# Attention phase: order of the unit steps, and where the Pool engine splits the output projection weight

A Trainium2 kernel in raw Bass, reviewed for correctness before it was run.

## The reference

~~~python
import numpy as np
import jax
import jax.numpy as jnp
def _softmax(x, axis=-1):
    return jax.nn.softmax(x, axis=axis)
def _gelu(x):
    return jax.nn.gelu(x, approximate=True)
def _silu(x):
    return jax.nn.silu(x)
def _sigmoid(x):
    return jax.nn.sigmoid(x)
def _layernorm(x, axis=-1, eps=1e-05):
    m = jnp.mean(x, axis=axis, keepdims=True)
    v = jnp.var(x, axis=axis, keepdims=True)
    return (x - m) / jnp.sqrt(v + eps)
def _scatter_add(tgt, idx, src, axis=0):
    return tgt.at[idx].add(src)
def _segment_sum(src, seg, n):
    return jax.ops.segment_sum(src, seg, n)
kernel_name = 'mk_macaron_d1_jaxref_r8_0c277a'
def setup_inputs(seed: int=0):
    np.random.seed(seed)
    _w = jnp.asarray
    def _L0_attn_setup():
        import jax, jax.numpy as jnp
        import numpy as np
        DIM_HEAD = 128
        HEADS = 16
        SCALE = DIM_HEAD ** (-0.5)
        def rotate_half(t):
            x1, x2 = jnp.split(t, 2, axis=-1)
            return jnp.concatenate((-x2, x1), axis=-1)
        def apply_rope(pos, t):
            return t * jnp.cos(pos) + rotate_half(t) * jnp.sin(pos)
        key = jax.random.key(seed)
        k0, k1, k2, k3 = jax.random.split(key, 4)
        b, n, dim = (2, 256, 256)
        inner = HEADS * DIM_HEAD
        return {'x': jax.random.normal(k0, (b, n, dim), jnp.float32), 'Wq': jax.random.normal(k1, (dim, inner), jnp.float32) * 0.02, 'Wkv': jax.random.normal(k2, (dim, 2 * DIM_HEAD), jnp.float32) * 0.02, 'Wout': jax.random.normal(k3, (inner, dim), jnp.float32) * 0.02}
    _L0_attn_in = _L0_attn_setup()
    def _L0_ffn_setup():
        import jax, jax.numpy as jnp
        import numpy as np
        B, S, H = (2, 256, 256)
        E, K, F = (32, 4, 176)
        FS = 704
        EPS = 1e-06
        CAP = 128
        key = jax.random.key(seed)
        ks = jax.random.split(key, 10)
        s = 0.02
        return {'hidden_states': jax.random.normal(ks[0], (B, S, H), jnp.float32), 'w_norm': 1.0 + 0.02 * jax.random.normal(ks[1], (H,), jnp.float32), 'w_router': s * jax.random.normal(ks[2], (H, E), jnp.float32), 'w_gate': s * jax.random.normal(ks[3], (E, H, F), jnp.float32), 'w_up': s * jax.random.normal(ks[4], (E, H, F), jnp.float32), 'w_down': s * jax.random.normal(ks[5], (E, F, H), jnp.float32), 'sw_gate': s * jax.random.normal(ks[6], (H, FS), jnp.float32), 'sw_up': s * jax.random.normal(ks[7], (H, FS), jnp.float32), 'sw_down': s * jax.random.normal(ks[8], (FS, H), jnp.float32), 'w_shared_gate': s * jax.random.normal(ks[9], (H, 1), jnp.float32)}
    _L0_ffn_in = _L0_ffn_setup()
    _d = {'L0_attn_x': _L0_attn_in['x'], 'L0_attn_Wq': _L0_attn_in['Wq'], 'L0_attn_Wkv': _L0_attn_in['Wkv'], 'L0_attn_Wout': _L0_attn_in['Wout'], 'L0_ffn_w_norm': _L0_ffn_in['w_norm'], 'L0_ffn_w_router': _L0_ffn_in['w_router'], 'L0_ffn_w_gate': _L0_ffn_in['w_gate'], 'L0_ffn_w_up': _L0_ffn_in['w_up'], 'L0_ffn_w_down': _L0_ffn_in['w_down'], 'L0_ffn_sw_gate': _L0_ffn_in['sw_gate'], 'L0_ffn_sw_up': _L0_ffn_in['sw_up'], 'L0_ffn_sw_down': _L0_ffn_in['sw_down'], 'L0_ffn_w_shared_gate': _L0_ffn_in['w_shared_gate']}
    _x0 = _d['L0_attn_x']
    _d['L0_attn_x'] = jax.random.normal(jax.random.fold_in(jax.random.key(seed), 1), (2, 1024, 256), dtype=_x0.dtype)
    del _x0
    return _d
def reference(L0_attn_x, L0_attn_Wq, L0_attn_Wkv, L0_attn_Wout, L0_ffn_w_norm, L0_ffn_w_router, L0_ffn_w_gate, L0_ffn_w_up, L0_ffn_w_down, L0_ffn_sw_gate, L0_ffn_sw_up, L0_ffn_sw_down, L0_ffn_w_shared_gate):
    def _L0_attn_ref(x, Wq, Wkv, Wout):
        import jax, jax.numpy as jnp
        import numpy as np
        DIM_HEAD = 128
        HEADS = 16
        SCALE = DIM_HEAD ** (-0.5)
        def rotate_half(t):
            x1, x2 = jnp.split(t, 2, axis=-1)
            return jnp.concatenate((-x2, x1), axis=-1)
        def apply_rope(pos, t):
            return t * jnp.cos(pos) + rotate_half(t) * jnp.sin(pos)
        b, n, dim = x.shape
        q = x @ Wq
        kv = x @ Wkv
        k, v = jnp.split(kv, 2, axis=-1)
        q = q.reshape(b, n, HEADS, DIM_HEAD).transpose(0, 2, 1, 3)
        inv_freq = 1.0 / 10000.0 ** (jnp.arange(0, DIM_HEAD, 2, dtype=jnp.float32) / DIM_HEAD)
        freqs = jnp.arange(n, dtype=jnp.float32)[:, None] * inv_freq[None, :]
        pos = jnp.concatenate((freqs, freqs), axis=-1)
        q = apply_rope(pos, q) * SCALE
        k = apply_rope(pos, k)
        sim = jnp.einsum('bhid,bjd->bhij', q, k)
        causal_mask = jnp.triu(jnp.ones((n, n), dtype=bool), 1)
        neg = -jnp.finfo(sim.dtype).max
        sim = jnp.where(causal_mask, neg, sim)
        sim = sim - jax.lax.stop_gradient(jnp.max(sim, axis=-1, keepdims=True))
        attn = jax.nn.softmax(sim, axis=-1)
        out = jnp.einsum('bhij,bjd->bhid', attn, v)
        out = out.transpose(0, 2, 1, 3).reshape(b, n, HEADS * DIM_HEAD)
        return out @ Wout
    def _L0_ffn_ref(hidden_states, w_norm, w_router, w_gate, w_up, w_down, sw_gate, sw_up, sw_down, w_shared_gate):
        import jax, jax.numpy as jnp
        import numpy as np
        B, S, H = (2, 256, 256)
        E, K, F = (32, 4, 176)
        FS = 704
        EPS = 1e-06
        CAP = 128
        inp = hidden_states
        xf = inp.astype(jnp.float32)
        var = jnp.mean(xf * xf, axis=-1, keepdims=True)
        x = (w_norm * (xf * jax.lax.rsqrt(var + EPS))).astype(inp.dtype)
        Bq, Sq, Hq = x.shape
        x = x.reshape(-1, Hq)
        T = Bq * Sq
        logits = x @ w_router
        probs = jax.nn.softmax(logits.astype(jnp.float32), axis=-1)
        w_topk, sel = jax.lax.top_k(probs, K)
        w_topk = w_topk.astype(x.dtype)
        flat_e = sel.reshape(-1)
        order = jnp.argsort(flat_e)
        sorted_e = flat_e[order]
        counts = jnp.zeros((E,), jnp.int32).at[flat_e].add(1)
        starts = jnp.cumsum(counts) - counts
        pos = jnp.arange(T * K) - starts[sorted_e]
        tok = order // K
        valid = pos < CAP
        dest = jnp.where(valid, pos, CAP)
        buf = jnp.zeros((E, CAP + 1, Hq), x.dtype).at[sorted_e, dest].set(x[tok])
        buf = buf[:, :CAP]
        g = jnp.einsum('ech,ehf->ecf', buf, w_gate)
        u = jnp.einsum('ech,ehf->ecf', buf, w_up)
        y = jnp.einsum('ecf,efh->ech', jax.nn.silu(g) * u, w_down)
        wv = w_topk.reshape(-1)[order] * valid.astype(x.dtype)
        gath = y[sorted_e, jnp.minimum(pos, CAP - 1)]
        out = jnp.zeros((T, Hq), x.dtype).at[tok].add(gath * wv[:, None])
        sh = jax.nn.silu(x @ sw_gate) * (x @ sw_up) @ sw_down
        sh = jax.nn.sigmoid(x @ w_shared_gate) * sh
        out = out + sh
        return inp + out.reshape(Bq, Sq, Hq)
    x = L0_attn_x
    x = x + 0.5 * _L0_ffn_ref(_layernorm(x, axis=-1), L0_ffn_w_norm, L0_ffn_w_router, L0_ffn_w_gate, L0_ffn_w_up, L0_ffn_w_down, L0_ffn_sw_gate, L0_ffn_sw_up, L0_ffn_sw_down, L0_ffn_w_shared_gate)
    x = x + _L0_attn_ref(_layernorm(x, axis=-1), L0_attn_Wq, L0_attn_Wkv, L0_attn_Wout)
    x = x + 0.5 * _L0_ffn_ref(_layernorm(x, axis=-1), L0_ffn_w_norm, L0_ffn_w_router, L0_ffn_w_gate, L0_ffn_w_up, L0_ffn_w_down, L0_ffn_sw_gate, L0_ffn_sw_up, L0_ffn_sw_down, L0_ffn_w_shared_gate)
    return x
_drawn_inputs = setup_inputs
def setup_inputs(seed=0):
    import zlib
    import numpy as np
    out = dict(_drawn_inputs(seed))
    spreads = {}
    factors = {'L0_attn_Wq': 8.0,
     'L0_attn_Wkv': 3.587,
     'L0_attn_Wout': 3.387,
     'L0_ffn_w_norm': 8.0,
     'L0_ffn_w_router': 8.0,
     'L0_ffn_w_gate': 8.0,
     'L0_ffn_w_up': 8.0,
     'L0_ffn_w_down': 8.0,
     'L0_ffn_sw_gate': 6.951,
     'L0_ffn_sw_up': 6.852,
     'L0_ffn_sw_down': 6.84,
     'L0_ffn_w_shared_gate': 8.0}
    for name, (base, spread) in spreads.items():
        noise = np.random.default_rng([zlib.crc32(name.encode()), seed]).standard_normal(out[name].shape)
        drawn = base * np.exp(spread * noise) if base else spread * noise
        out[name] = jnp.asarray(drawn.astype(out[name].dtype))
    for name, factor in factors.items():
        out[name] = (out[name] * factor).astype(out[name].dtype)
    return out
~~~

## The kernel before

This version passed the check below.

Parts that the change does not touch are left out, as marked.

~~~python
from contextlib import ExitStack
import numpy as np
import concourse.bass as bass
from concourse import mybir
F32 = mybir.dt.float32
F32R = mybir.dt.float32r
F16 = mybir.dt.float16
BF16 = mybir.dt.bfloat16
U32 = mybir.dt.uint32
ALU = mybir.AluOpType
ACT = mybir.ActivationFunctionType
AX = mybir.AxisListType.X
P = 128
BATCH, SEQ, D = 2, 1024, 256
NT = BATCH * SEQ // P
DC = D // P
BLK = 4
NB = NT // BLK
SBT = 256
SB = NT * P // SBT
EARLY = 2
PLACES_AT, TABLES_AT = 5, (8, 11)
LAG = 10
E, TOPK, FE, CAP = 32, 4, 176, 128
FH = FE // 2
FS = 704
FT = -(-FS // P)
HEADS, DH = 16, 128
HG = 4
SCALE = DH ** -0.5
QT = SEQ // P
UNITS = QT * HEADS // HG
STEPS = (("turn", 0), ("scores", 0), ("project_queries",), ("project",), ("turn", 1), ("scores", 1), ("turn", 2),
         ("values", 0), ("turn", 3), ("scores", 2), ("turn_queries",), ("scores", 3), ("values", 1))
HALVES = 2
HALF = DH // 2
RING = HG + 2
LN_EPS, RMS_EPS = 1e-5, 1e-6
W_LOADS = 4
MASKED = -3e38
EXP_ZERO = -87.3
FAR = 65536.0
MAGIC = 12582912.0
EG, AS, BS = 16, 8, 16
CONST = {}
_at = 0
for _name, _n in (("ident", P), ("mask", P), ("before", P), ("cos", QT * HALF), ("sin", QT * HALF),
                  ("cos_scaled", QT * HALF),
                  ("own", EG), ("expert", E), ("first_slot", E), ("token", NT)):
    CONST[_name] = (_at, _n)
    _at += _n
CONST_COLS = _at
def constants():
    c = np.zeros((P, CONST_COLS), np.float32)
    def put(name, value):
        at, n = CONST[name]
        c[:, at:at + n] = value
    p = np.arange(P)
    put("ident", np.eye(P))
    put("mask", np.where(p[None, :] > p[:, None], MASKED, 0.0))
    put("before", p[:, None] < p[None, :])
    inv = (1.0 / np.float32(10000.0) ** (np.arange(0, DH, 2, dtype=np.float32) / np.float32(DH))).astype(np.float32)
    pos = (np.arange(SEQ, dtype=np.float32)[:, None] * inv[None, :]).astype(np.float32)
    for name, f, scale in (("cos", np.cos, 1.0), ("sin", np.sin, 1.0), ("cos_scaled", np.cos, SCALE)):
        put(name, (f(pos).astype(np.float32) * np.float32(scale)).reshape(QT, P, HALF).transpose(1, 0, 2).reshape(P, QT * HALF))
    put("own", p[:, None] // AS == np.arange(EG)[None, :])
    put("expert", np.arange(E))
    put("first_slot", np.arange(E) * CAP)
    put("token", p[:, None] + P * np.arange(NT)[None, :])
    return c
def one(i):
    return bass.ds(i, 1)
class Chain:
    def __init__(self, eng, sem):
        self.eng, self.sem, self.base, self.n = eng, sem, 0, 0
    def link(self, ins):
        self.n += 1
        ins.then_inc(self.sem, 1)
        self.eng.wait_ge(self.sem, self.base + self.n)
    def enter(self, i, links):
        self.start, self.links = self.base + self.n, links
        self.base, self.n = self.start + i * links, 0
    def leave(self, iterations):
        assert self.n == self.links, (self.n, self.links)
        self.base, self.n = self.start + iterations * self.links, 0
def split_matmul(nc, out, w, x, start, stop):
    (w_hi, w_lo), (x_hi, x_lo) = w, x
    nc.tensor.matmul(out, w_hi, x_hi, start=start, stop=False)
    nc.tensor.matmul(out, w_hi, x_lo, start=False, stop=False)
    return nc.tensor.matmul(out, w_lo, x_hi, start=False, stop=stop)
def ffn(nc, layer, env):
    ctx = ExitStack()
    def sb(name, shape, dt):
        return ctx.enter_context(nc.sbuf_tensor(f"{name}_{layer}", shape, dt))
    semaphores = []
    def sem(name):
        semaphores.append(nc.alloc_semaphore(name=f"{name}_{layer}"))
        return semaphores[-1]
    with ctx:
        x, const, bank = env["x"], env["const"], env["bank"]
        ident, ones_b, before_b = env["ident"], env["ones_b"], env["before_b"]
        w_norm, w_route = env["w_norm"], env["w_route"]
        xr_dram, y_dram = env["xr_dram"], env["y_dram"]
        dram = env["dram"]
        h = sb("h", [P, NT, D], F32)
        xT = [sb(f"xT{k}", [P, DC, NT * P], F32R) for k in range(2)]
        place = env["place"]
        GU, DOWN = 4 * DC * FE, 8 * D
        xTf = place[:, 2 * GU + DOWN:2 * GU + DOWN + DC * BLK * P].rearrange("p (c t) -> p c t", c=DC)
        xr = [sb(f"xr{k}", [P, BLK, D], F32) for k in range(2)]
        stats = env["stats"]
        mv = sb("mv", [P, NT, 2], F32)
        half_p = sb("half_p", [P, NT], F32)
        ve = sb("ve", [P, NT], F32)
        rstd = sb("rstd", [P, NT], F32)
        shift = sb("shift", [P, NT], F32)
        msq = sb("msq", [P, NT], F32)
        rrms = sb("rrms", [P, NT], F32)
        logitsT = [sb(f"logitsT{k}", [E + 1, BLK * P], F32) for k in range(2)]
        logits = sb("logits", [P, NT, E + 1], F32)
        top = sb("top", [P, NT], F32)
        diff = sb("diff", [P, NT, E], F32)
        key = sb("key", [P, NT, E], F32)
        probs = sb("probs", [P, NT, E], F32)
        sig = sb("sig", [P, NT], F32)
        val8 = sb("val8", [P, NT, 8], F32)
        idx8 = sb("idx8", [P, NT, 8], U32)
        idxf = sb("idxf", [P, NT, TOPK], F32)
        onehot = sb("onehot", [P, NT, TOPK, E], BF16)
        chosen2 = sb("chosen2", [P, NT, 2, E], BF16)
        chosen = sb("chosen", [P, NT, E], BF16)
        den = sb("den", [P, NT], F32)
        wk = sb("wk", [P, NT, TOPK], F32)
        late = diff
        slot = sb("slot", [P, NT, E], F32)
        slotk = sb("slotk", [P, NT, TOPK], F32)
        slotu = sb("slotu", [P, NT * TOPK], U32)
        row_a = probs
        row_ah = sb("row_ah", [P, NT, E], F16)
        row_bh = sb("row_bh", [P, NT, E], F16)
        hot_a = sb("hot_a", [P, NT, EG, AS], F16)
        hot_b = sb("hot_b", [P, BS, NT, EG], F16)
        picked = hot_b[:, :, :, :].rearrange("p b t e -> p (b t e)").bitcast(F32)\
            .rearrange("p (t k e) -> p t k e", t=NT, k=TOPK)
# ... lines 145 to 170 left out
        LAST = FS - (FT - 1) * P
# ... lines 172 to 238 left out
        @block.gpsimd
        def _(pool):
            nc.gpsimd.memset(half_p[:, :], -0.5).then_inc(s["pool_own"], 1)
            for w in (ws_gate, ws_up):
                for k in range(2):
                    nc.gpsimd.memset(w[k][:, :, FS:].bitcast(F32), 0.0).then_inc(s["ws_zero"], 1)
            for k in range(2):
                nc.gpsimd.memset(ws_down[k][:, FT - 1, :].bitcast(F32), 0.0).then_inc(s["ws_zero"], 1)
            pool.wait_ge(s["pool_own"], 1)
            order = [(0, 0), (0, 1), (1, 0), (0, 2), (1, 1), (0, 3), (1, 2), (1, 3)]
            for norm, blk in order:
                b = slice(blk * BLK, (blk + 1) * BLK)
                if norm == 0:
                    pool.wait_ge(s["ve_ready"], blk + 1)
                    nc.gpsimd.tensor_tensor(rstd[:, b], ve[:, b], half_p[:, b], ALU.pow).then_inc(s["rstd_ready"], 1)
                else:
                    pool.wait_ge(s["msq_ready"], blk + 1)
                    nc.gpsimd.tensor_tensor(rrms[:, b], msq[:, b], half_p[:, b], ALU.pow).then_inc(s["rrms_ready"], 1)
            if layer == 0:
                make_tables(nc, pool, env)
            pool.wait_ge(s["ws_in"], 16 * 4)
            parts = ((ws_gate, raw_gate, slice(0, P), slice(0, DC), slice(0, FS)), (ws_up, raw_up, slice(0, P), slice(0, DC), slice(0, FS)),
                     (ws_down, raw_down, slice(0, P), slice(0, FT - 1), slice(0, D)), (ws_down, raw_down, slice(0, LAST), slice(FT - 1, FT), slice(0, D)))
            pool.wait_ge(s["ws_zero"], 6)
            for n, (w, raw, p, c, f) in enumerate(parts):
                if n:
                    pool.wait_ge(s["ws_ready"], n)
                nc.gpsimd.tensor_scalar(w[0][p, c, f], raw[p, c, f], 1.0, 1.0, ALU.mult, ALU.mult).then_inc(s["pool_own"], 1)
                pool.wait_ge(s["pool_own"], n + 2)
                nc.gpsimd.tensor_tensor(w[1][p, c, f], raw[p, c, f], w[0][p, c, f].bitcast(F32), ALU.subtract).then_inc(s["ws_ready"], 1)
            def early_hidden(n):
                pool.wait_ge(s["su_copied"], n + 1)
                nc.gpsimd.tensor_tensor(s_val[n % 2][:, :], s_gate[n % 2][:, :], s_upc[n % 2][:, :], ALU.mult).then_inc(s["s_val_ready"], 1)
                pool.wait_ge(s["s_hi"], n + 1)
                nc.gpsimd.tensor_tensor(s_hid[1][:, n % FT, :], s_val[n % 2][:, :], s_hid[0][:, n % FT, :].bitcast(F32),
                                        ALU.subtract).then_inc(s["s_lo"], 1)
            def early_sum(blk):
                for q in range(SBT // P):
                    t = blk * (SBT // P) + q
                    pool.wait_ge(s["so_copied"], t + 1)
                    nc.gpsimd.tensor_tensor(h[:, t, :], h[:, t, :], s_sum[t % 2][:, :], ALU.add).then_inc(s["so_used"], 1)
            for n in range(EARLY * FT):
                early_hidden(n)
                if n % FT == FT - 1 and n >= FT:
                    early_sum(n // FT - 1)
            early_sum(EARLY - 1)
            for k in range(2):
                pool.wait_ge(xr_saved[k], 16 * NB // 2)
            pool.wait_ge(s["source_ready"], 16 * AS)
            for e in range(E):
                k = e % 4
                if e >= 4:
                    pool.wait_ge(s["xeT_turned"], e - 3)
                nc.gpsimd.indirect_dma_start(xe[k][:, :], None, xr_dram[:, :],
                                             bass.IndirectOffsetOnAxis(source[:, e:e + 1], 0)).then_inc(xe_in[k], 16)
            for k in range(4):
                pool.wait_ge(ye_out[k], 16 * E // 4 + 16)
            pool.wait_ge(s["slots_ready"], 1)
            for t in range(NT):
                k = t % 4
                if t >= 4:
                    pool.wait_ge(s["back_used"], t - 3)
                for j in range(TOPK):
                    n = t * TOPK + j
# ... lines 303 to 306 left out
        def _(act):
# ... lines 308 to 352 left out
            def shared_high(n):
                blk, f = divmod(n, FT)
                act.wait_ge(s["s_val_ready"], n + 1)
                if blk and f < FT - 1:
                    act.wait_ge(s["s_hid_used"], (blk - 1) * (FT - 1) + f + 1)
                elif blk:
# ... lines 359 to 370 left out
            for n in range(EARLY * FT):
                if n + 1 < EARLY * FT:
                    shared_gate(n + 1)
                shared_high(n)
                if n % FT == FT - 1 and n >= FT:
                    early_out(n // FT - 1)
            early_out(EARLY - 1)
# ... lines 378 to 399 left out
        def _(dve):
# ... lines 401 to 422 left out
            def rows(blk):
                dve.wait_ge(s["rrms_ready"], blk + 1)
                if layer == 0 and blk == 0:
                    dve.wait_ge(env["w_in"], 16 * W_LOADS)
                if blk >= 2:
# ... lines 428 to 563 left out
            def close_all():
                nonlocal closed
                first = closed
                while closed < summed and (closed + 1) * TOPK <= n:
                    dve.wait_ge(s["back_used"], closed + 1)
                    close(closed)
# ... lines 570 to 586 left out
            for m in range(EARLY * FT, SB * FT):
# ... lines 588 to 594 left out
                step()
                if m % FT == FT - 1 and m >= (EARLY + 1) * FT:
                    shared_out()
            step()
# ... lines 599 to 604 left out
        def _(pe):
# ... lines 606 to 651 left out
            def shared_down(n):
                blk, f = divmod(n, FT)
                pe.wait_ge(s["s_lo"], n + 1)
                for q in range(SBT // P):
                    t = blk * (SBT // P) + q
                    if f == 0 and t >= 2:
                        pe.wait_ge(s["so_used"], t - 1)
                    r = slice(q * P, (q + 1) * P)
# ... lines 660 to 700 left out
            pe.wait_ge(s["so_used"], EARLY * (SBT // P))
            def turn(it, q):
                e = it * 4 + q
                pe.wait_ge(xe_in[q % 4], it * 16 + 16 * (q // 4 + 1))
# ... lines 705 to 725 left out
                pe.wait_ge(s["e_hidT_ready"], e + 3)
                pe.wait_ge(s["ye_ready"], e + 1)
                for f in range(2):
                    ins = nc.tensor.matmul(bank(4 + q % 2)[:, 0:D], e_hidT[q % 2][:, f, :], we_down[0:FH, q // 2, q % 2, f, :],
                                           start=f == 0, stop=f == 1)
                ins.then_inc(s["y_done"], 1)
            def four_experts(it, first=False, last=False):
                for q in range(4):
                    gate_up(it, q)
                    if not first or q:
                        down(it * 4 + q - 1, (q - 1) % 4)
                    if not last or q < 2:
                        turn(it, q + 2)
                    turn_hidden(it, q)
            turn(0, 0)
            turn(0, 1)
            four_experts(0, first=True)
            with pe.Fori(1, E // 4 - 1) as it:
                four_experts(it)
            four_experts(E // 4 - 1, last=True)
            down(E - 1, 3)
            pe.wait_ge(s["ye_ready"], E + 2)
            pe.wait_ge(s["e_hidT_ready"], E + 2)
            for n in range(EARLY * FT, (SB + 1) * FT):
                if n < SB * FT:
                    shared_in(n)
                if n >= (EARLY + 1) * FT:
                    shared_down(n - FT)
    return semaphores
def attention(nc, env):
    ctx = ExitStack()
    def sb(name, shape, dt):
        return ctx.enter_context(nc.sbuf_tensor(f"a_{name}", shape, dt))
    def two(name, shape):
        return [sb(f"{name}_{part}", shape, F32R) for part in ("hi", "lo")]
    with ctx:
        x, const, bank, dram = env["x"], env["const"], env["bank"], env["dram"]
        ident, ident_b, mask_b = env["ident"], env["ident_b"], env["mask_b"]
        def table(name):
            at, n = CONST[name]
            return const[:, at:at + n].rearrange("p (t d) -> p t d", t=QT)
        cos, sin, cos_scaled = table("cos"), table("sin"), table("cos_scaled")
        w_q = two("w_q", [P, DC, HEADS * DH])
        w_kv = two("w_kv", [P, DC, 2 * DH])
        w_out = two("w_out", [P, HEADS, D])
        stats = env["stats"]
        mv = sb("mv", [P, NT, 2], F32)
        half_p = sb("half_p", [P, NT], F32)
        ve = sb("ve", [P, NT], F32)
        rstd = sb("rstd", [P, NT], F32)
        shift = sb("shift", [P, NT], F32)
        xnT = two("xnT", [P, DC, SEQ])
        k_sin = sb("k_sin", [P, DH], F32)
        k_cos = sb("k_cos", [P, DH], F32)
        k_rot = [sb(f"k_rot{k}", [P, DH], F32) for k in range(2)]
        kT = two("kT", [P, SEQ])
        v = two("v", [P, QT, DH])
        q_cos = sb("q_cos", [P, HG, DH], F32)
        q_sin = sb("q_sin", [P, HG, DH], F32)
        q_rot = sb("q_rot", [P, HG, DH], F32)
        xn = [q_rot[:, 2 * k:2 * k + 2, :].rearrange("p h d -> p (h d)") for k in range(2)]
        qT = [two(f"qT{k}", [P, HG, P]) for k in range(2)]
        peak = sb("peak", [P, RING], F32)
        total = sb("total", [P, RING], F32)
        weight = sb("weight", [P, RING], F32)
        probs = env["place"][:, :].rearrange("p (k t) -> p k t", k=RING)
        pT = two("pT", [P, QT, HG, P])
        oT = two("oT", [P, HG, P])
        SLOT_HEADS = 3
        out_slots = [(k, slice(k * SLOT_HEADS, min((k + 1) * SLOT_HEADS, HEADS))) for k in range(-(-HEADS // SLOT_HEADS))]
        def raw_out(k, heads):
            n = heads.stop - heads.start
            return probs[:, k, 2 * P:2 * P + n * D].rearrange("p (h f) -> p h f", h=n)
        names = ("out_in kv_split ve_ready rstd_ready dve_own half_ready w_hi w_lo out_hi out_split xn_ready xn_turned xnT_hi "
                 "xnT_ready kv_done v_hi v_ready kv_read k_rot_ready k_turned kT_hi kT_ready q_done q_parts q_rotated q_turned "
                 "qT_hi qT_ready s_done max_ready exp_done weight_ready probs_ready p_turned pT_hi pT_ready o_done oT_hi oT_ready "
                 "a_done x_ready").split()
        s = {n: ctx.enter_context(nc.semaphore(f"a_{n}")) for n in names}
        def group_count(i):
            return -(-(i + 1) // 4)
        turned = np.cumsum([0] + [group_count(n // (HG * HG)) for n in range(UNITS * HG)]).tolist()
        TURNED = turned[-1]
        NH = UNITS * HG
        def score(n):
            return bank(n % 4) if n // (HG * HG) < 4 else env["bank2"](2 * (n % 2))
        def heads_of(half):
            return slice(half * HG // HALVES, (half + 1) * HG // HALVES)
        def values_bank(half):
            n = HG // HALVES * P
            return bank(7)[:, half * n:(half + 1) * n].rearrange("p (h t) -> p h t", t=P)
        def scores_held(n):
            return 4 if n // (HG * HG) < 4 else 2
        block = ctx.enter_context(nc.Block())
        @block.sync
        def _(sp):
            sp.wait_ge(s["w_lo"], DC)
            sp.wait_ge(s["kv_split"], 1)
            wout = dram["Wout"].rearrange("(c p) f -> p c f", p=P)
            for k, heads in out_slots:
                sp.dma_start(raw_out(k, heads), wout[:, heads, :]).then_inc(s["out_in"], 16)
        @block.gpsimd
        def _(pool):
            pool.sem_inc(s["q_rotated"], 1)
            nc.gpsimd.memset(half_p[:, :], -0.5).then_inc(s["half_ready"], 1)
            pool.wait_ge(s["half_ready"], 1)
            pool.wait_ge(s["ve_ready"], 1)
            nc.gpsimd.tensor_tensor(rstd[:, :], ve[:, :], half_p[:, :], ALU.pow).then_inc(s["rstd_ready"], 1)
            for c in range(DC):
                pool.wait_ge(s["w_hi"], c + 1)
                nc.gpsimd.tensor_tensor(w_q[1][:, c, :], env["raw_q"][:, c, :], w_q[0][:, c, :].bitcast(F32), ALU.subtract).then_inc(s["w_lo"], 1)
            pool.wait_ge(s["out_in"], 16 * len(out_slots))
            for k, heads in out_slots:
                nc.gpsimd.tensor_scalar(w_out[0][:, heads, :], raw_out(k, heads), 1.0, 1.0, ALU.mult, ALU.mult).then_inc(s["out_hi"], 1)
            for k, heads in out_slots:
                pool.wait_ge(s["out_hi"], k + 1)
                nc.gpsimd.tensor_tensor(w_out[1][:, heads, :], raw_out(k, heads), w_out[0][:, heads, :].bitcast(F32),
                                        ALU.subtract).then_inc(s["out_split"], 1)
            for b in range(BATCH):
                def rotate(u):
                    pool.wait_ge(s["q_parts"], b * UNITS + (u + 1))
                    if b or u:
                        pool.wait_ge(s["q_turned"], b * UNITS + u)
                    nc.gpsimd.tensor_tensor(q_rot[:, :, :], q_cos[:, :, :], q_sin[:, :, :], ALU.add).then_inc(s["q_rotated"], 1)
                rotate(0)
                for u in range(UNITS):
                    keys = (u // HG + 1) * P
                    for j in range(HG):
                        n = u * HG + j
                        k = n % RING
                        if j == 0 and u + 1 < UNITS:
                            rotate(u + 1)
                        pool.wait_ge(s["weight_ready"], b * NH + (n + 1))
                        nc.gpsimd.tensor_scalar(probs[:, k, 0:keys], probs[:, k, 0:keys], weight[:, k:k + 1], 1.0,
                                                ALU.mult, ALU.mult).then_inc(s["probs_ready"], 1)
        @block.scalar
        def _(act):
            act.sem_inc(s["pT_hi"], 1)
            for c in range(DC):
                act.wait_ge(env["q_in"], 16)
                nc.scalar.copy(w_q[0][:, c, :], env["raw_q"][:, c, :]).then_inc(s["w_hi"], 1)
            with act.Fori(0, BATCH) as b:
                def turned_keys(i):
                    act.wait_ge(s["k_turned"], b * QT + (i + 1))
                    nc.scalar.copy(kT[0][:, i * P:(i + 1) * P], bank(i % 2)[:, 0:P]).then_inc(s["kT_hi"], 1)
                for i in range(QT):
                    act.wait_ge(s["xn_turned"], b * QT + (i + 1))
                    nc.scalar.copy(xnT[0][:, :, i * P:(i + 1) * P], bank(4 + i % 2)[:, 0:DC * P].rearrange("p (c t) -> p c t", c=DC))\
                        .then_inc(s["xnT_hi"], 1)
                    if i >= 1:
                        act.wait_ge(s["kv_done"], b * QT + i)
                        nc.scalar.copy(v[0][:, i - 1, :], bank(7 - i % 2)[:, DH:2 * DH]).then_inc(s["v_hi"], 1)
                    if i >= 2:
                        turned_keys(i - 2)
                act.wait_ge(s["kv_done"], b * QT + QT)
                nc.scalar.copy(v[0][:, QT - 1, :], bank(7)[:, DH:2 * DH]).then_inc(s["v_hi"], 1)
                turned_keys(QT - 2)
                turned_keys(QT - 1)
                def queries(u):
                    act.wait_ge(s["q_turned"], b * UNITS + (u + 1))
                    nc.scalar.copy(qT[u % 2][0][:, :, :], bank(6).rearrange("p (h t) -> p h t", h=HG)).then_inc(s["qT_hi"], 1)
                def turned_probs(u, j):
                    i, n = u // HG, u * HG + j
                    for g in range(group_count(i)):
                        m = min(4, i + 1 - 4 * g)
                        at = turned[n] + g
                        act.wait_ge(s["p_turned"], b * TURNED + (at + 1))
                        nc.scalar.copy(pT[0][:, 4 * g:4 * g + m, j, :],
                                       bank(4 + at % 2)[:, 0:m * P].rearrange("p (m t) -> p m t", m=m)).then_inc(s["pT_hi"], 1)
                def exponentials(u, j):
                    n = u * HG + j
                    k = n % RING
                    keys = (u // HG + 1) * P
                    act.wait_ge(s["max_ready"], b * NH + (n + 1))
                    if u == 2 * HG and j == 0:
                        act.wait_ge(s["out_split"], len(out_slots))
                    if n >= RING:
                        act.wait_ge(s["p_turned"], b * TURNED + turned[n - RING + 1])
                    nc.scalar.activation(probs[:, k, 0:keys], score(n)[:, 0:keys], ACT.Exp, bias=peak[:, k:k + 1],
                                         accum_out=total[:, k:k + 1]).then_inc(s["exp_done"], 1)
                def half_values(u, half):
                    act.wait_ge(s["o_done"], b * UNITS * HALVES + (u * HALVES + half + 1))
                    nc.scalar.copy(oT[0][:, heads_of(half), :], values_bank(half)).then_inc(s["oT_hi"], 1)
                queries(0)
                for u in range(UNITS + 1):
                    for step in STEPS:
                        if step[0] == "turn" and u:
                            turned_probs(u - 1, step[1])
                        if step[0] == "scores" and u < UNITS:
                            exponentials(u, step[1])
                        if step[0] == "turn_queries" and u + 1 < UNITS:
                            queries(u + 1)
                        if step[0] == "values" and u:
                            half_values(u - 1, step[1])
        @block.vector
        def _(dve):
            own = Chain(dve, s["dve_own"])
            link = own.link
            dve.sem_inc(s["x_ready"], 1)
            dve.sem_inc(s["pT_ready"], 1)
            for t in range(NT):
                ins = nc.vector.bn_aggr(mv[:, t, :], stats[:, t, :])
            link(ins)
            nc.vector.tensor_scalar(ve[:, :], mv[:, :, 1], LN_EPS, None, ALU.add).then_inc(s["ve_ready"], 1)
            dve.wait_ge(env["kv_in"], 16)
            link(nc.vector.tensor_copy(w_kv[0][:, :, :], env["raw_kv"]))
            nc.vector.tensor_tensor(w_kv[1][:, :, :], env["raw_kv"], w_kv[0][:, :, :].bitcast(F32), ALU.subtract).then_inc(s["kv_split"], 1)
            dve.wait_ge(s["rstd_ready"], 1)
            link(nc.vector.scalar_tensor_tensor(shift[:, :], mv[:, :, 0], -1.0, rstd[:, :], ALU.mult, ALU.mult))
            with dve.Fori(0, BATCH) as b:
                def rows(i):
                    return x[:, one(b * QT + i), :].rearrange("p n d -> p (n d)")
                def low(out, src, high):
                    return nc.vector.tensor_tensor(out, src, high.bitcast(F32), ALU.subtract)
                def parts(src, a_cos, a_sin, i, heads, cos, scale):
                    shape = [P, heads, 2, HALF]
                    q = src.rearrange("p (h s d) -> p h s d", h=heads, s=2)
                    c = cos[:, i:i + 1, :].unsqueeze(1).to_broadcast(shape)
                    d = sin[:, i:i + 1, :].to_broadcast([P, heads, HALF])
                    nc.vector.tensor_tensor(a_cos.rearrange("p h (s d) -> p h s d", s=2), q, c, ALU.mult)
                    nc.vector.scalar_tensor_tensor(a_sin[:, :, 0:HALF], q[:, :, 1, :], -scale, d, ALU.mult, ALU.mult)
                    return nc.vector.scalar_tensor_tensor(a_sin[:, :, HALF:DH], q[:, :, 0, :], scale, d, ALU.mult, ALU.mult)
                def turned_input(i):
                    dve.wait_ge(s["xnT_hi"], b * QT + (i + 1))
                    at = slice(i * P, (i + 1) * P)
                    low(xnT[1][:, :, at], bank(4 + i % 2)[:, 0:DC * P].rearrange("p (c t) -> p c t", c=DC),
                        xnT[0][:, :, at]).then_inc(s["xnT_ready"], 1)
                def turned_keys(i):
                    dve.wait_ge(s["kT_hi"], b * QT + (i + 1))
                    at = slice(i * P, (i + 1) * P)
                    low(kT[1][:, at], bank(i % 2)[:, 0:P], kT[0][:, at]).then_inc(s["kT_ready"], 1)
                def key_value(i):
                    dve.wait_ge(s["kv_done"], b * QT + (i + 1))
                    kv = bank(6 + i % 2)
                    dve.wait_ge(s["v_hi"], b * QT + (i + 1))
                    low(v[1][:, i, :], kv[:, DH:2 * DH], v[0][:, i, :])
                    parts(kv[:, 0:DH], k_cos[:, :].unsqueeze(1), k_sin[:, :].unsqueeze(1), i, 1, cos, 1.0).then_inc(s["kv_read"], 1)
                    dve.wait_ge(s["kv_read"], b * QT + (i + 1))
                    if i >= 2:
                        dve.wait_ge(s["k_turned"], b * QT + (i - 1))
                    nc.vector.tensor_tensor(k_rot[i % 2][:, :], k_cos[:, :], k_sin[:, :], ALU.add).then_inc(s["k_rot_ready"], 1)
                    dve.wait_ge(s["k_rot_ready"], b * QT + (i + 1))
                def normal_rows(i):
                    if i >= 2:
                        dve.wait_ge(s["xn_turned"], b * QT + (i - 1))
                    nc.vector.tensor_scalar(xn[i % 2][:, :], rows(i), rstd[:, one(b * QT + i)], shift[:, one(b * QT + i)],
# ... lines 971 to 1018 left out
                for u in range(UNITS + 1):
                    for step in STEPS:
                        if step[0] == "turn" and u:
                            turned_probs(u - 1, step[1])
                        if step[0] == "project" and u >= 2:
                            add_to_x(u - 2)
                        if step[0] == "scores" and u < UNITS:
                            maximum(u, step[1])
                        if step[0] == "scores" and 0 < u * HG + step[1] <= NH:
                            normal(u * HG + step[1] - 1)
                        if step == ("scores", 0) and u + 1 < UNITS:
                            query_parts(u + 1)
                        if step[0] == "turn_queries" and u + 1 < UNITS:
                            queries(u + 1)
                        if step[0] == "values" and u:
                            half_values(u - 1, step[1])
                add_to_x(UNITS - 1)
        @block.tensor
        def _(pe):
            with pe.Fori(0, BATCH) as b:
# ... lines 1039 to 1069 left out
                def project_queries(u):
# ... lines 1071 to 1073 left out
                    else:
                        pe.wait_ge(s["kv_read"], b * QT + QT)
                    at, heads = slice(i * P, (i + 1) * P), slice(g * HG * DH, (g + 1) * HG * DH)
                    for c in range(DC):
                        ins = split_matmul(nc, bank(6), (xnT[0][:, c, at], xnT[1][:, c, at]),
                                           (w_q[0][:, c, heads], w_q[1][:, c, heads]), c == 0, c == DC - 1)
                    ins.then_inc(s["q_done"], 1)
                def turn_queries(u):
                    pe.wait_ge(s["q_rotated"], b * UNITS + (u + 2))
                    for j in range(HG):
                        ins = nc.tensor.transpose(bank(6)[:, j * P:(j + 1) * P], q_rot[:, j, :], ident)
                    ins.then_inc(s["q_turned"], 1)
                def scores(u, j):
                    i, n = u // HG, u * HG + j
                    if j == 0:
# ... lines 1089 to 1099 left out
                def turn_probs(u, j):
                    i, n = u // HG, u * HG + j
                    pe.wait_ge(s["probs_ready"], b * NH + (n + 1))
                    for g in range(group_count(i)):
# ... lines 1104 to 1109 left out
                        ins.then_inc(s["p_turned"], 1)
                def values(u, half):
                    i = u // HG
                    pe.wait_ge(s["pT_ready"], b * TURNED + (turned[u * HG + heads_of(half).stop] + 1))
# ... lines 1114 to 1121 left out
                def project(u):
                    pe.wait_ge(s["oT_ready"], b * UNITS * HALVES + (u + 1) * HALVES)
                    if u == 0:
                        pe.wait_ge(s["out_split"], len(out_slots))
                    for j in range(HG):
                        hd = u % HG * HG + j
# ... lines 1128 to 1131 left out
                project_queries(0)
                turn_queries(0)
                for u in range(UNITS + 1):
                    for step in STEPS:
                        if step[0] == "turn" and u:
                            turn_probs(u - 1, step[1])
                        if step[0] == "scores" and u < UNITS:
                            scores(u, step[1])
                        if step[0] == "project_queries" and u + 1 < UNITS:
                            project_queries(u + 1)
                        if step[0] == "project" and u >= 2:
                            project(u - 2)
                        if step[0] == "turn_queries" and u + 1 < UNITS:
                            turn_queries(u + 1)
                        if step[0] == "values" and u:
                            values(u - 1, step[1])
                project(UNITS - 1)
def load_all(sp, env):
# ... lines 1150 to 1158 left out
    ):
        sp.dma_start(dst, src, allow_slow_non_contiguous=True).then_inc(env["w_in"], 16)
def make_tables(nc, pool, env):
    nc.gpsimd.memset(env["ones_b"], 1.0).then_inc(env["tables_ready"], 1)
    pool.wait_ge(env["w_in"], 16 * W_LOADS)
    for dst, src in (("before_b", "before"), ("ident_b", "ident"), ("mask_b", "mask")):
        at, n = CONST[src]
        nc.gpsimd.tensor_copy(env[dst], env["const"][:, at:at + n]).then_inc(env["tables_ready"], 1)
def macaron(nc, dram):
    with ExitStack() as ctx:
        def sb(name, shape, dt=F32):
            return ctx.enter_context(nc.sbuf_tensor(name, shape, dt))
        const = sb("const", [P, CONST_COLS])
        ps = ctx.enter_context(nc.psum_tensor("ps", [P, 8 * 512], F32))
        env = {
# ... lines 1174 to 1183 left out
            "xr_dram": nc.dram_tensor("xr_rows", [NT * P, D], F32, kind="Internal").ap(),
            "y_dram": nc.dram_tensor("expert_rows", [E * CAP, D], F32, kind="Internal").ap(),
            "x_in": [ctx.enter_context(nc.semaphore(f"x_in{k}")) for k in range(NB)],
        }
        for n in ("w_in", "tables_ready", "kv_in", "q_in"):
            env[n] = ctx.enter_context(nc.semaphore(n))
# ... lines 1190 to 1197 left out
INPUTS = ("attn_x", "attn_Wq", "attn_Wkv", "attn_Wout", "ffn_w_norm", "ffn_w_router", "ffn_w_gate", "ffn_w_up",
          "ffn_w_down", "ffn_sw_gate", "ffn_sw_up", "ffn_sw_down", "ffn_w_shared_gate")
def kernel(**inputs):
# ... lines 1201 to 1207 left out
    for name, a in arrays.items():
        dram[name.split("_", 2)[-1]] = nc.dram_tensor(name, a.shape, mybir.dt.from_np(a.dtype), kind="ExternalInput").ap()
    dram["out"] = nc.dram_tensor("out", (BATCH * SEQ, D), F32, kind="ExternalOutput").ap()
# ... lines 1211 to 1214 left out
~~~

## The change

The Pool engine used to split all of Wout into its high and low float32r parts before the first query rotation, so the first attention units waited for that work. The split is now done slot by slot, one slot after each of the first six probability scalings of the first batch. The query transposes also move ahead of the third score step, so the next unit's queries are ready earlier. The same arithmetic is done, with less waiting at the start of the phase and inside each unit.

~~~diff
--- before.py
+++ after.py
@@ -30,9 +30,9 @@
 SCALE = DH ** -0.5
 QT = SEQ // P
 UNITS = QT * HEADS // HG
 STEPS = (("turn", 0), ("scores", 0), ("project_queries",), ("project",), ("turn", 1), ("scores", 1), ("turn", 2),
-         ("values", 0), ("turn", 3), ("scores", 2), ("turn_queries",), ("scores", 3), ("values", 1))
+         ("values", 0), ("turn", 3), ("turn_queries",), ("scores", 2), ("scores", 3), ("values", 1))
 HALVES = 2
 HALF = DH // 2
 RING = HG + 2
 LN_EPS, RMS_EPS = 1e-5, 1e-6
@@ -832,13 +832,14 @@
             nc.gpsimd.tensor_tensor(rstd[:, :], ve[:, :], half_p[:, :], ALU.pow).then_inc(s["rstd_ready"], 1)
             for c in range(DC):
                 pool.wait_ge(s["w_hi"], c + 1)
                 nc.gpsimd.tensor_tensor(w_q[1][:, c, :], env["raw_q"][:, c, :], w_q[0][:, c, :].bitcast(F32), ALU.subtract).then_inc(s["w_lo"], 1)
-            pool.wait_ge(s["out_in"], 16 * len(out_slots))
-            for k, heads in out_slots:
+            def split_out(n):
+                k, heads = out_slots[n]
+                if n == 0:
+                    pool.wait_ge(s["out_in"], 16 * len(out_slots))
                 nc.gpsimd.tensor_scalar(w_out[0][:, heads, :], raw_out(k, heads), 1.0, 1.0, ALU.mult, ALU.mult).then_inc(s["out_hi"], 1)
-            for k, heads in out_slots:
-                pool.wait_ge(s["out_hi"], k + 1)
+                pool.wait_ge(s["out_hi"], n + 1)
                 nc.gpsimd.tensor_tensor(w_out[1][:, heads, :], raw_out(k, heads), w_out[0][:, heads, :].bitcast(F32),
                                         ALU.subtract).then_inc(s["out_split"], 1)
             for b in range(BATCH):
                 def rotate(u):
@@ -856,8 +857,10 @@
                             rotate(u + 1)
                         pool.wait_ge(s["weight_ready"], b * NH + (n + 1))
                         nc.gpsimd.tensor_scalar(probs[:, k, 0:keys], probs[:, k, 0:keys], weight[:, k:k + 1], 1.0,
                                                 ALU.mult, ALU.mult).then_inc(s["probs_ready"], 1)
+                        if b == 0 and n < len(out_slots):
+                            split_out(n)
         @block.scalar
         def _(act):
             act.sem_inc(s["pT_hi"], 1)
             for c in range(DC):
~~~

## The check

The check is the build for the chip, then a run in the instruction-level simulator with its race detector on. The run must end, and the outputs must be finite and agree with the reference within bounds. The ways it can end:

A. it passes
B. a data race: two accesses to the same memory (SBUF, PSUM or DRAM) that nothing orders, a PSUM bank conflict among them
C. a semaphore race: a wait that different increments can meet, or an increment or clear that is not ordered with a wait and can change what the wait sees
D. deadlock or hang: instructions wait on each other for ever, whether the build finds the cycle, the simulator stops, or the run times out
E. NaN or inf turns up in an output or on the way
F. wrong values: finite, but they differ from the reference by more than the check allows
G. a read of memory that was never written or still holds another tile's data, or an access out of bounds
H. the build refuses the kernel: no space, an operand or instruction that the hardware rules do not allow, or a check of the builder such as low-precision accumulation
I. the chip stops the program with an error

## The review, before the run

**Raw Wout against the probability ring.** `raw_out` places slot k in `probs[:, k, 2 * P:2 * P + n * D]`, at most columns 256 to 1023. Previously all slots were consumed before `rotate(0)`, so no probabilities existed yet. Now ACT, Pool and PE use `probs[:, k, 0:keys]` while raw data is still in the row.
- For u = 0..3 `keys` is 128 and for u = 4..7 it is 256, so accesses stop at column 255.
- The first overlap is u = 8 (n = 32, keys 384). There ACT runs `if u == 2 * HG and j == 0: act.wait_ge(s["out_split"], len(out_slots))`. This wait used to be redundant and now carries the ordering. Later exponentials follow it in ACT order.
- Pool scales in place over `0:keys` only, and PE transposes at most i+1 blocks. Neither reaches the raw columns early.

**Slot counts.** `SLOT_HEADS` = 3 over 16 heads gives six slots, the last with one head. `b == 0 and n < len(out_slots)` fires for n = 0..5, once each. Pool's batch loop is a Python `range`, so the condition is static. `out_split` and `out_hi` each end at 6, and Pool alone increments them.

**Inside `split_out`.** The first call waits for `out_in` at 96, which is all six DMAs. The subtraction reads `w_out[0]` after `pool.wait_ge(s["out_hi"], n + 1)`, so the write-then-read has a completion wait. Keeping this wait matters.

**PE's use of `w_out`.** `project(0)` runs in loop u = 2 and waits for `out_split` at 6. The sixth split follows scaling n = 5, which needs `normal(5)`. DVE does that at ("scores", 2) of loop u = 1. Pool's `rotate(2)`, before n = 4, needs `q_parts` 3 (loop 1, after scores 0) and `q_turned` 2 (loop 0). All of these come before loop 2, so there is no cycle.

**Moved query transposes.** PE, ACT and DVE all iterate the same `STEPS`, so they move together. `turn_queries(u+1)` needs `rotate(u+1)`. That rotation needs `query_parts(u+1)`, done at ("scores", 0) of the same loop, and Pool's earlier scaling n = 4u-1. `normal(4u-1)` precedes `query_parts` in that same DVE step. Nothing on the path needs scores 2 or 3 of the current unit. `q_rotated` is 1 + (u+2) after `rotate(u+1)` in batch 0, exactly the value waited for.

**Buffers around the move.**
- `qT[(u+1) % 2]` was last read by scores of u-1, which PE issued before the transposes. `q_turned` therefore covers the reuse.
- Bank 6 keeps its relative order: project queries, DVE parts, rotate, transposes, ACT high, DVE low. Scores use banks 0–3.
- `peak`, `total` and `weight` have six slots. `maximum(n)` still follows `normal(n-2)`, which is far enough ahead.
- `probs` reuse still waits for `p_turned` of n-6. At j = 2 that is `turn` 0 of the same loop, already issued.
- With two score slots in flight, scores (u, 2) need the exponential of (u, 0), which still precedes the query copy on ACT.

**Lost implicit order.** Formerly everything after `rotate(0)` was also after the Wout load, and so after `w_lo`. ACT's first write to `probs` must still follow Pool's read of `raw_q`. `project_queries(0)` reads `w_q[1]` and comes before `rotate(0)` in both versions. The passing version must therefore already order PE after `w_lo` independently of the Wout path. That wait is in omitted lines, as would be any early wait on `out_split`. This inference deserves the least trust.

**Numerics and build.** The instructions, shapes and dtypes are the same, so the values are unchanged. The closure's local `k` does not disturb the loop's `k`. No new allocation appears.

Chances: A 91%, B 3%, C 1%, D 3%, E 0.3%, F 0.7%, G 0.4%, H 0.4%, I 0.2%.

Forecast: A

## The result

The version passed the check.

## Which parts matter

Each of these was run through the same check:

- the change without its part at lines 34 to 34 (from `("values", 0), ("turn", 3), ("scores", 2), ("turn_queries",), ("scores`) of the kernel before: passed the check
- the change without its part at lines 860 to 860 (from `@block.scalar`) of the kernel before: deadlocked ("DeadlockException: Deadlock detected! / simulate(): machine quiescent with 35 timeline(s) still parked — deadlock: /   core 0 I-12870: parked on SemWait { wait: SyncWait { sync_type: semaphore, id: 97, ant_name: Some("barrier_Pool_Activation_PE_DVE_SP_release"), wait_mode: sem_ge_imm, wait_value: Some(1), wait_reg: None }, receive_overhead_ns: 0 }")

## Why

The check passed, so every ordering that the change relies on held in that simulated run. Two things were moved: the query transposes inside `STEPS`, and the splitting of Wout on Pool.

**Raw Wout inside the probability ring.** Slot k of Wout lies in `probs[:, k, 2 * P:2 * P + n * D]`, that is columns 256 up to at most 1023. The ring is now in use while raw weights still wait there. What keeps the two apart at first is the column range: `keys = (u // HG + 1) * P` is 128 for u = 0 to 3 and 256 for u = 4 to 7. Columns 0 to 255 never meet the raw data.

The first overlap is u = 8, with 384 keys. Before it ACT executes `if u == 2 * HG and j == 0:` and then `act.wait_ge(s["out_split"], len(out_slots))`. All later exponentials follow that wait in ACT's order. That wait is the direct order but not the only one. PE waits for `out_split` at `project(0)` in loop u = 2, issues the scores of u = 8 after that, and ACT's exponential waits for `max_ready`, which depends on those scores through DVE lines left out. A version without ACT's wait was not run.

**Counts.** Sixteen heads in threes make six slots. `if b == 0 and n < len(out_slots):` calls `split_out` for n = 0 to 5, so `out_split` ends at 6, the value that PE and ACT wait for. Only the first call needs the `out_in` wait, because it waits for all six loads at once.

In the printed code this call site is the only source of the increments, and the run without the added calls fits that. In that run `split_out` is defined but never called, and the program deadlocks. By code order, the first waiter on `out_split` among the printed lines is PE at `project(0)` in loop u = 2, and ACT's wait at u = 8 comes later. The holder would be Pool's split in the trips n = 0 to 5, which no longer exists. The one parked line printed is a block barrier release, so it does not itself name PE.

**Position of the sixth split.** It follows the scaling of n = 5, which needs `normal(5)`. DVE reaches that at ("scores", 2) of loop u = 1, since 1·4 + 2 − 1 = 5. PE waits for the split in loop u = 2, so there is no cycle.

The margin is finite. `normal(7)` falls at ("scores", 0) of loop 2, before `project` in the step list. `normal(8)` falls after `maximum(2, 1)`, whose scores PE issues only after `project(0)`. A split tied to n = 8 or later would therefore make PE and Pool wait for each other (not run).

**High part before low part.** The subtraction reads `w_out[0]`, just written by the same engine. `pool.wait_ge(s["out_hi"], n + 1)` lets the write complete first. The count is right because slots are now handled strictly in turn.

**Query transposes.** PE, ACT and DVE walk the same `STEPS`. `turn_queries(u + 1)` needs `rotate(u + 1)`, which Pool issues after scaling n = 4u − 1 and after `query_parts(u + 1)`. DVE does `normal(4u − 1)` and then `query_parts(u + 1)` at ("scores", 0) of the same loop. Scores 2 and 3 are not on that path, so moving ahead of scores 2 closes no loop. The run with the old order also passed, so correctness does not depend on this part.

**Not settled.** The old code put the whole Wout load before `rotate(0)`. Whether other accesses to `place` once leaned on that depends partly on lines left out. The pass shows no race was reported, but it does not show which line provides the order. No run shows a gain in time.

## On a chip

The pass leaves the speed open: by the Trainium skill's page "SBUF — State Buffer", a Pool instruction that reads SBUF contends with a VectorE instruction that has two SBUF inputs, and the splits now run while VectorE works on the units; whether any of that work has two SBUF inputs depends on lines left out. Whether the float32r rounding of the split matches on a chip rests on nothing shown.

## The review in hindsight

The forecast was right. Two steps decided it: working out that 256 keys is the widest access before u = 8 and that ACT's wait stands there, and placing the sixth split (`normal(5)`, loop u = 1) before PE's `project(0)` in loop u = 2. The doubt about lost implicit order was correctly marked as resting on omitted lines.

One remark is too strong: that ACT's wait "now carries the ordering". PE's wait at `project(0)` in loop u = 2 comes before PE's scores of u = 8, and ACT's exponential waits for `max_ready`, which depends on those scores through DVE lines left out. That chain stands in both versions, so ACT's wait is a second order beside it. The forecast did not depend on the remark.

The review also showed that the sixth split comes early enough without saying how late it could come. By the step lists the limit is n = 7 (not run).

## What to carry to other kernels

When a block of work is moved from a prologue into a pipelined loop, count that it still runs exactly as often as its waiters expect; the run that lost the new call site deadlocked. Then place the last moved piece and its first waiter in code order on every engine between them, and find the latest trip that would still come before that waiter without a cycle. Where the moved work shares a buffer with the loop, compute which trip first touches the shared bytes and look for a wait on the completion of the moved work that comes before it, on that engine or through another.
